# A change to a kernel

A Trainium2 kernel in raw Bass. Each change is traced through the code before it is run; then its result is given, and at the end why.

## The inputs

From the reference program:

~~~python
kernel_name = 'mk_macaron_d2_jaxref_r8_c91a48'
~~~

The reference program's inputs, by name, type and shape:

~~~text
L0_attn_x: float32 [2, 1024, 256]
L0_attn_w_qkv: float32 [6144, 256]
L0_attn_w_out: float32 [256, 2048]
L0_ffn_w_gate_up: float32 [2048, 256]
L0_ffn_w_proj: float32 [256, 1024]
L1_attn_W_Q: float32 [256, 256]
L1_attn_W_K: float32 [256, 256]
L1_attn_W_V: float32 [256, 256]
L1_ffn_gate_w: float32 [8, 256]
L1_ffn_gate_b: float32 [8]
L1_ffn_W1: float32 [8, 128, 256]
L1_ffn_W2: float32 [8, 256, 128]
L1_ffn_W3: float32 [8, 128, 256]
L1_ffn_Ws1: float32 [128, 256]
L1_ffn_Ws2: float32 [256, 128]
L1_ffn_Ws3: float32 [128, 256]
~~~

## The kernel

This version passes the check below. Parts that the changes do not touch are left out, as marked.

~~~python
import math
from collections import namedtuple
import numpy as np
import concourse.bass as bass
from concourse import mybir
from concourse.alu_op_type import AluOpType as ALU
B, S, D = 2, 1024, 256
P = 128
TT = S // P
DC = D // P
HALF = 512
NHALF = S // HALF
TPH = HALF // P
HEADS, HD = 16, 128
PAIRS = HEADS // 2
FF = 4 * D
FT = FF // P
GROUP = 64
NE, EI = 8, 128
# ... lines 20 to 25 left out
def shape_tables():
# ... lines 27 to 40 left out
    xpos = np.stack([x.T for x in (cos * scale, sin * scale, cos * down, sin * down)], 1).astype(f).copy()
# ... lines 42 to 45 left out
    small[:, 1:9] = NE - np.arange(NE)
# ... lines 47 to 51 left out
        self.sem, self.stages, self.per_pair, self.per_head, self.first = sem, stages, per_pair, per_head, first
# ... lines 53 to 65 left out
def build_program(nc, x, w_qkv, w_out, w_gu, w_proj, W_Q, W_K, W_V, gate_w, gate_b, W1, W2, W3, Ws1, Ws2, Ws3,
# ... lines 67 to 70 left out
    AX = mybir.AxisListType.X
# ... lines 72 to 74 left out
    def sb(name, shape, dt):
        n = size_of[dt]
        for s in shape[1:]:
            n *= s
# ... lines 79 to 85 stand in the diff
    x16 = sb("x16", [P, B, DC, NHALF, 2, HALF], fp16)
    wffn_at = place["at"]
    WguT = sb("WguT", [P, DC, 2 * FF], bf16)
    WpT = sb("WpT", [P, FT, D], f32r)
    gwT = sb("gwT", [P, DC, NE], f32)
    gwT_hi = sb("gwT_hi", [P, DC, NE], fp16)
    gwT_lo = sb("gwT_lo", [P, DC, NE], fp16)
    gb = sb("gb", [P, NE], f32)
    stats = sb("stats", [P, B, TT, 6], f32)
    mean = sb("mean", [P, B, TT], f32)
    dev = sb("dev", [P, B, TT], f32)
    ve = sb("ve", [P, B, TT], f32)
    rstd = sb("rstd", [P, B, TT], f32)
    w_sq = sb("w_sq", [P, 4 + SQ_PIECES], f32)
# ... lines 100 to 122 left out
    XN = sb("XN", [P, TT, D], f32)
# ... lines 124 to 131 left out
    rank = small[:, 1:1 + NE]
# ... lines 133 to 150 left out
        for part, groups, at in (("gu", NG_GU, of_gu), ("p", NG_P, of_p)):
# ... lines 152 to 163 left out
    gw_raw = sb("gw_raw", [NE, D], f32)
# ... lines 165 to 207 left out
    w_all = [sb("w_all0", [P, HEADS, D], f32)]
# ... lines 209 to 249 left out
    NLN = len(LN_X)
# ... lines 251 to 346 left out
    with ctx:
# ... lines 348 to 351 left out
        bank = [two_banks[i // 2][:, (i % 2) * HALF:(i % 2 + 1) * HALF] for i in range(8)]
        consts_in = signal("consts_in")
        QUANT = [(0, 0, NG_GU // 2), (0, NG_GU // 2, NG_GU), (1, 0, NG_P)]
        w_in, w_abs, w_bf16, w_sign, w_signed, quant_step = (
# ... lines 356 to 360 left out
        setup_T, setup_copied, setup_copied_v = signal("setup_T"), signal("setup_copied"), signal("setup_copied_v")
# ... lines 362 to 367 left out
        xn_ready = signal("xn_ready", NLN * TT, stages=NLN)
# ... lines 369 to 396 left out
        w_all_in = [signal(f"w_all_in{m}") for m in range(3)]
        w_squared, w_norm_psum, w_norm_made, w_root_made, w_scales = (
            signal(n) for n in ("w_squared", "w_norm_psum", "w_norm_made", "w_root_made", "w_scales"))
# ... lines 400 to 409 left out
        pt_in = [signal(f"pt_in{i}", 0, 2 * 16 * BLOCKS) for i in range(4)]
        pv_done, rinv_done = signal("pv_done", 0, 4 * BLOCKS), signal("rinv_done", 0, BLOCKS)
# ... lines 412 to 422 stand in the diff
               + [(e, c) for e in (3, 4, 5) for c in range(QUARTERS)]
               + [(e, c) for h in range(B) for e in (6, 7, 8) for c in (2 * h, 2 * h + 1)])
# ... lines 425 to 452 left out
        def _(sp):
            for i in range(2):
                sp.dma_start(of_part(raw, i).rearrange("p (r g) k -> p r (g k)", r=FT),
                             w_gu[i * FF:(i + 1) * FF].rearrange("(r p) d -> p r d", p=P)).then_inc(w_in[i].sem, 16)
            sp.dma_start(raw[1][:].rearrange("p (r g) k -> p r (g k)", r=DC),
                         w_proj.rearrange("(r p) h -> p r h", p=P)).then_inc(w_in[2].sem, 16)
            sp.dma_start(ident[:], t_ident).then_inc(consts_in.sem, 16)
            sp.dma_start(small[:], t_small).then_inc(consts_in.sem, 16)
            sp.dma_start(ones_all[:], t_ones).then_inc(consts_in.sem, 16)
            sp.dma_start(l_ones[:], t_ones[0:3]).then_inc(consts_in.sem, 16)
            sp.dma_start(X[:, 0], x[0].rearrange("(t p) d -> p t d", p=P)).then_inc(x_in[0].sem, 16)
            sp.dma_start(gw_raw[:], gate_w).then_inc(consts_in.sem, 16)
            sp.dma_start(gb[:], gate_b.rearrange("(a e) -> a e", a=1).broadcast_to([P, NE])).then_inc(consts_in.sem, 16)
            def load_qkv(n, m):
                sp.dma_start(a_raw[:, m], w_qkv_v[m, n]).then_inc(a_in[m].sem, 16)
            def load_wo(n):
                sp.dma_start(o_raw[:], w_out_v[n]).then_inc(o_in.sem, 16)
            def load_into(k, e):
                to = moe_raw[:, k % 2]
                if e < NE:
# ... lines 473 to 475 left out
                sp.dma_start(to[:, 0, :], w1).then_inc(moe_in[k % 2].sem, 16)
                sp.dma_start(to[:, 1, :], w3).then_inc(moe_in[k % 2].sem, 16)
                sp.dma_start(to[:, 2, :].rearrange("p (c i) -> p c i", c=DC),
                             w2.rearrange("(c p) i -> p c i", p=P)).then_inc(moe_in[k % 2].sem, 16)
            def load_for_norm(k):
                if k >= 2:
                    sp.wait_ge(l_squared.sem, 2 * (k - 1))
# ... lines 483 to 485 left out
                for m, w in enumerate((W_Q, W_K, W_V)):
                    sp.dma_start(moe_raw[:, k % 2, m, :], w[(k - NX) * P:(k - NX + 1) * P]).then_inc(moe_in[k % 2].sem, 16)
            def load_expert(q):
                if q >= 2:
                    sp.wait_ge(mo_wT.sem, 2 * (q - 1))
                else:
                    sp.wait_ge(l_squared.sem, 2 * NX + q + 1)
                load_into(N_NORM_LOADS + q, q % NX)
            load_for_norm(0)
            load_for_norm(1)
            w_all_v = w_qkv.rearrange("(m n p) d -> m p n d", m=3, p=P)
# ... lines 497 to 503 stand in the diff
            for m in range(3):
                load_qkv(0, m)
            load_wo(0)
            for i in range(3):
                sp.wait_ge(w_psum.sem, w_psum.in_head(0, i + 1))
                load_qkv(1, W_ORDER[i])
            for p in range(NP):
                n = p // B
                for z in range(SLOTS):
                    block, cols = z // 4, slice(z % 4 * P, (z % 4 + 1) * P)
                    if z % 4 == 0 and (p or block >= 2):
                        sp.wait_ge(pv_done.sem, pv_done.in_pair(p, 4 * (block - 1)))
                    sp.wait_ge(ph_done.sem, ph_done.in_pair(p, z + 1))
                    sp.dma_start_transpose(out=PT_hi[:, block % 2, :, cols], in_=Ph[:, z % 4, :]).then_inc(pt_in[z % 4].sem, 16)
                    sp.wait_ge(pl_done.sem, pl_done.in_pair(p, z + 1))
                    sp.dma_start_transpose(out=PT_lo[:, block % 2, :, cols], in_=Pl[:, z % 4, :]).then_inc(pt_in[z % 4].sem, 16)
                    if p % B and z in (3, 9, 11) and n + 2 < PAIRS:
                        i = (3, 9, 11).index(z)
                        sp.wait_ge(w_psum.sem, w_psum.in_head(n + 1, i + 1))
                        load_qkv(n + 2, W_ORDER[i])
                    if p % B == 0 and z == 13 and n + 1 < PAIRS:
                        sp.wait_ge(wo_psum.sem, wo_psum.in_head(n, 1))
# ... lines 526 to 535 left out
            sp.wait_ge(x_added.sem, x_added.before(0, 3))
            for m, w in enumerate((W_Q, W_K, W_V)):
                sp.dma_start(r_raw[:, m], w.rearrange("(c p) o -> p c o", p=P)).then_inc(ret_in.sem, 16)
            for q in range(4, 2 * NX):
                load_expert(q)
                if q < 8:
                    sp.dma_start(xpos[:, q - 4], t_xpos[:, q - 4]).then_inc(tables_in.sem, 16)
                if q == 8:
                    sp.dma_start(decay[:], t_decay).then_inc(tables_in.sem, 16)
            for b in range(B):
                dst = out.rearrange("b (h t p) d -> b h p t d", p=P, h=NHALF)[b:b + 1]
                for half in range(NHALF):
                    sp.wait_ge(x_added.sem, x_final(b, NLN, (half + 1) * TPH - 1))
                    sp.dma_start(dst[:, half].rearrange("a p t d -> p (a t) d"),
                                 X[:, b, half * TPH:(half + 1) * TPH, :]).then_inc(x_out.sem, 16)
            sp.wait_ge(x_out.sem, B * NHALF * 16)
        @block.gpsimd
        def _(pool):
            def rsqrt_ln(b, l, half):
                pool.wait_ge(ln_var.sem, ln_var.at(b, NHALF * l + half + 1))
# ... lines 556 to 562 stand in the diff
            signed_scale(0)
            rsqrt_ln(0, 0, 0)
            signed_scale(1)
            signed_scale(2)
            def ffn(f, l):
                def lo(s):
                    pool.wait_ge(h_hi_done.sem, h_hi_done.in_head(f, s + 1))
                    at = (slice(None), s // FT % NHALF, s % FT, slice(None))
                    nc.gpsimd.tensor_tensor(hT_lo[at], ff_h[:, s % 3, :], fl(hT_hi[at]), ALU.subtract).then_inc(h_lo_pool.sem, 1)
                def sum_squares(s):
# ... lines 573 to 579 left out
                    nc.gpsimd.tensor_tensor(sq_sum[:, phase % NHALF, ht % 2, :], sq_sum[:, phase % NHALF, (ht - 1) % 2, :], ff_sq[:, s % 2, :],
                                            ALU.add).then_inc(sq_added.sem, 1)
                def rsqrt_rms(phase):
                    pool.wait_ge(ms_ready.sem, ms_ready.in_head(f, phase + 1))
                    tiles = slice(phase % NHALF * TPH, (phase % NHALF + 1) * TPH)
                    nc.gpsimd.tensor_tensor(inv05[:, tiles], ms4[:, tiles], neg_half[:, tiles], ALU.pow).then_inc(inv_ready.sem, 1)
                rsqrt_ln(0, l, 1)
                for s in range(NS):
# ... lines 588 to 594 left out
                    if phase in (1, 2) and ht == 2:
                        rsqrt_ln(1, l, phase - 1)
                    if phase == 2 and ht == 4:
# ... lines 598 to 604 stand in the diff
                        pool.wait_ge(l_step.sem, 5)
                        nc.gpsimd.tensor_tensor(l_root[:], l_norm[:], neg_half[:, 0:3], ALU.pow).then_inc(l_rooted.sem, 1)
                rsqrt_rms(len(PHASES) - 1)
# ... lines 608 to 612 left out
            def rope_lo(j, c):
                r, k = j // 4, QKO[j % 4]
                cols = slice(k % 2 * HALF, (k % 2 + 1) * HALF)
                pool.wait_ge(qk_hi.sem, c(qk_hi, j + 1))
                nc.gpsimd.tensor_tensor(QK_lo[:, r, k // 2, cols], rp_q[:, j % 2, :], QK_hi[:, r, k // 2, cols],
                                        ALU.subtract).then_inc(qk_lo.sem, 1)
            def attention_pair(body, base):
# ... lines 620 to 623 left out
                def probs_lo(z, d):
                    k = ((base + d) * SLOTS + z) % 3
                    pool.wait_ge(ph_done.sem, of(ph_done, z + 1, d))
                    nc.gpsimd.tensor_tensor(Pl[:, z % 4, :], Pm[:, k, :], Ph[:, z % 4, :], ALU.subtract).then_inc(pl_done.sem, 1)
# ... lines 628 to 666 left out
            def experts(m, l):
                rsqrt_ln(1, l, 0)
                rsqrt_ln(1, l, 1)
                for i, (e, c) in enumerate(UPS):
                    slot = (m * NX + e) % LAG
                    pool.wait_ge(mo_hi_done.sem, mo_hi_done.in_head(m, i + 1))
                    nc.gpsimd.tensor_tensor(mT_lo[:, slot, c, :], mo_h[:, i % 2, :], mT_hi[:, slot, c, :],
                                            ALU.subtract).then_inc(mo_lo_done.sem, 1)
# ... lines 675 to 677 left out
            def rotation(b, groups):
                for g in groups:
# ... lines 680 to 682 left out
                    nc.gpsimd.tensor_tensor(rot[:, g % 2, 0, :], rot[:, g % 2, 0, :], rot[:, g % 2, 1, :], ALU.subtract).then_inc(r_even.sem, 1)
                    for n, (which, chunk) in enumerate(((2, 1), (0, 0))):
                        pool.wait_ge(r_qhi.sem, r_qhi.at(b, 2 * g + n + 1))
                        nc.gpsimd.tensor_tensor(rq_lo[:, m, chunk, cols], rot[:, g % 2, which, :], fl(rq_hi[:, m, chunk, cols]),
                                                ALU.subtract).then_inc(r_qlo.sem, 1)
            def retention(b, l):
# ... lines 689 to 692 left out
                for i, (nh, mt, c0) in enumerate(RET_STEPS):
                    pool.wait_ge(r_athi.sem, r_athi.at(b, i + 1))
                    nc.gpsimd.tensor_tensor(at_lo[:, mt, c0:], ra_[:, i % 4, c0:], fl(at_hi[:, mt, c0:]),
                                            ALU.subtract).then_inc(r_atlo.sem, 1)
# ... lines 697 to 707 left out
        def _(act):
            copy = ACT.Copy
# ... lines 710 to 714 left out
            def bf16_of(i):
                nc.scalar.activation(of_part(q_w, i), of_part(raw, i), copy).then_inc(w_bf16[i].sem, 1)
# ... lines 717 to 722 left out
            def ln_hi_part(b, l, half, c, src):
                act.wait_ge(xT_psum.sem, xT_psum.at(b, l * LN_GROUPS + half * DC + c + 1))
                nc.scalar.activation(x16[:, b, c, half, 0, :], src, copy).then_inc(xT_hi_done.sem, 1)
            def ln_hi(b, l, half):
                for c in range(DC):
                    ln_hi_part(b, l, half, c, bank[6 + c])
            act.wait_ge(consts_in.sem, 96)
# ... lines 730 to 742 stand in the diff
            def down_weights(i):
# ... lines 744 to 752 stand in the diff
                    act.wait_ge(gate_ready.sem, gate_ready.in_head(f, s + 1))
                    if s >= 2:
                        act.wait_ge(h_ready.sem, h_ready.in_head(f, s - 1))
                    nc.scalar.activation(ff_s[:, s % 2, :], bank[2 * (s % 2)], ACT.Silu).then_inc(silu_done.sem, 1)
                def hi(s):
                    act.wait_ge(h_ready.sem, h_ready.in_head(f, s + 1))
                    nc.scalar.activation(hT_hi[:, s // FT % NHALF, s % FT, :], ff_h[:, s % 3, :], copy).then_inc(h_hi_done.sem, 1)
                def square(s):
# ... lines 761 to 766 left out
                    nc.scalar.activation(to, ff_h[:, s % 3, :], ACT.Square).then_inc(h_sq_done.sem, 1)
                for s in range(NS):
# ... lines 769 to 772 left out
                        square(s - 1)
                    if phase == 0 and ht == 3:
# ... lines 775 to 782 stand in the diff
                        ln_hi(0, l + 1, ht // 4)
                hi(NS - 1)
# ... lines 785 to 791 left out
            def weights_hi(m, src, ready):
                act.wait_ge(w_psum.sem, ready)
                act.wait_ge(w_scales.sem, N_SCALES)
                nc.scalar.activation(aT_hi[:, m].rearrange("p c o -> p (c o)"), src, copy,
                                     scale=w_inv[:, m:m + 1]).then_inc(w_hi_done.sem, 1)
            def values_hi(k, i, src, ready):
                act.wait_ge(v_psum.sem, ready)
                nc.scalar.activation(V_hi[:, k, 2 * i:2 * i + 2, :].rearrange("p t o -> p (t o)"), src, copy).then_inc(v_hi_done.sem, 1)
            def rope_shift_step(j, src, ready):
                act.wait_ge(qk_psum.sem, ready)
                nc.scalar.activation(rp_s[0:64, j % 2, :], src[64:128, :], copy).then_inc(rope_shift.sem, 1)
                nc.scalar.activation(rp_s[64:128, j % 2, :], src[0:64, :], copy).then_inc(rope_shift.sem, 1)
            def rope_hi(j, summed, order=QKO):
                r, k = j // 4, order[j % 4]
                act.wait_ge(rope_sum.sem, summed)
                nc.scalar.activation(QK_hi[:, r, k // 2, k % 2 * HALF:(k % 2 + 1) * HALF], rp_q[:, j % 2, :],
                                     copy).then_inc(qk_hi.sem, 1)
            def attention_pair(body, base):
# ... lines 810 to 813 left out
                def exponentials(z):
# ... lines 815 to 820 left out
                    nc.scalar.activation(Pm[:, k, :], two_banks[z % 2][:], ACT.Exp, bias=nbias[:, z:z + 1],
                                         scale=s_scale[:], accum_out=rsum[:, z:z + 1]).then_inc(exp_done.sem, 1)
                def probs_hi(z):
# ... lines 824 to 828 left out
                    nc.scalar.activation(Ph[:, z % 4, :], Pm[:, (base * SLOTS + z) % 3, :], copy).then_inc(ph_done.sem, 1)
                def out_hi(w, d):
# ... lines 831 to 835 left out
                    nc.scalar.activation(O_hi[:], bank[4 + w % 2], copy).then_inc(o_hi_done.sem, 1)
                def norm_squares(k):
                    act.wait_ge(moe_in[k % 2].sem, 48 * (k // 2 + 1))
                    raw = moe_raw[:, k % 2]
                    if k < NX:
                        nc.scalar.activation(raw[:, 0:2, :], raw[:, 0:2, :], ACT.Square, accum_out=l_sq[:, 0, k:k + 1]).then_inc(l_squared.sem, 1)
                        nc.scalar.activation(raw[:, 2, :], raw[:, 2, :], ACT.Square, accum_out=l_sq[:, 1, k:k + 1]).then_inc(l_squared.sem, 1)
                    else:
                        nc.scalar.activation(raw, raw, ACT.Square, accum_out=l_sq_r[:, k - NX:k - NX + 1]).then_inc(l_squared.sem, 1)
# ... lines 845 to 956 left out
            def rotation(b, groups):
                for g in groups:
                    m, half = RET_QK[g]
                    for n, (which, chunk, sig) in enumerate(((2, 1, r_odd), (0, 0, r_even))):
                        act.wait_ge(sig.sem, sig.at(b, g + 1))
                        nc.scalar.activation(rq_hi[:, m, chunk, half * HALF:(half + 1) * HALF], rot[:, g % 2, which, :],
                                             copy).then_inc(r_qhi.sem, 1)
            def retention(b, l):
                def v_hi(t):
                    act.wait_ge(r_v_ready.sem, r_v_ready.at(b, t + 1))
                    nc.scalar.activation(rv_hi[:, t, :], bank[4 + t % 4][:, 0:D], copy).then_inc(r_vhi.sem, 1)
# ... lines 968 to 974 left out
                for i, (nh, mt, c0) in enumerate(RET_STEPS):
# ... lines 976 to 978 left out
                    nc.scalar.activation(at_hi[:, mt, c0:], ra_[:, i % 4, c0:], copy).then_inc(r_athi.sem, 1)
# ... lines 980 to 996 left out
        def _(dve):
            nc.disable_value_cache = True
            def ln_statistics(b, l, t):
                if l:
                    dve.wait_ge(x_added.sem, x_final(b, l, t))
                nc.vector.bn_stats(stats[:, b, t, :], X[:, b, t, :]).then_inc(ln_stats.sem, 1)
            def ln_variance(b, l, half):
                step = [(NHALF * l + half) * N_LN_STEPS]
                tiles = slice(half * TPH, (half + 1) * TPH)
# ... lines 1006 to 1011 left out
                mean_, dev_, ve_ = (x[:, b, tiles] for x in (mean, dev, ve))
                dve.wait_ge(ln_stats.sem, ln_stats.at(b, l * TT + (half + 1) * TPH))
                done(nc.vector.tensor_tensor(mean_, mean_e, mean_o, ALU.add))
                done(nc.vector.tensor_tensor(dev_, mean_e, mean_o, ALU.subtract))
                done(nc.vector.tensor_tensor(ve_, m2_e, m2_o, ALU.add))
# ... lines 1017 to 1019 left out
                done(nc.vector.tensor_scalar(ve_, ve_, 1.0 / D, LN_EPS, ALU.mult, ALU.add))
                joined()
                nc.vector.tensor_tensor(ve_, ve_, dev_, ALU.add).then_inc(ln_var.sem, 1)
# ... lines 1023 to 1030 stand in the diff
            def ln_lo(b, l, half):
                for c in range(DC):
                    ln_lo_part(b, l, half, c, bank[6 + c])
            def part(i, n, q):
                if n:
                    dve.wait_ge(quant_step[i].sem, n)
                return of_part(q, i)
            def over_groups(q):
                return q.unsqueeze(2).broadcast_to([P, q.shape[1], GROUP])
            for i in range(len(QUANT)):
                dve.wait_ge(w_abs[i].sem, 1)
                nc.vector.tensor_reduce(part(i, 0, q_sum), part(i, 0, q_abs), AX, ALU.add).then_inc(quant_step[i].sem, 1)
            for i in range(len(QUANT)):
                nc.vector.tensor_scalar(part(i, 0, q_scale), part(i, 1, q_sum), 1.0 / GROUP, None, ALU.mult).then_inc(quant_step[i].sem, 1)
            for i in range(len(QUANT)):
                nc.vector.tensor_scalar(part(i, 0, q_scale2), part(i, 2, q_scale), 1e-8, None, ALU.max).then_inc(quant_step[i].sem, 1)
            for i in range(len(QUANT)):
                nc.vector.tensor_scalar(part(i, 0, q_thr), part(i, 3, q_scale2), 0.5 + 1 / 512, None, ALU.mult).then_inc(quant_step[i].sem, 1)
            def mask(i):
                nc.vector.tensor_tensor(part(i, 0, q_mask), part(i, 0, q_abs), over_groups(part(i, 4, q_thr)),
                                        ALU.is_gt).then_inc(quant_step[i].sem, 1)
            def quantised(i):
                dve.wait_ge(w_signed[i].sem, 1)
                nc.vector.tensor_tensor(part(i, 0, q_what), part(i, 5, q_mask), part(i, 0, q_sign), ALU.mult).then_inc(quant_step[i].sem, 1)
            def difference(i):
                dve.wait_ge(w_bf16[i].sem, 1)
                nc.vector.tensor_tensor(part(i, 0, q_diff), part(i, 6, q_what), part(i, 0, q_w), ALU.subtract).then_inc(quant_step[i].sem, 1)
            def straight_through(i):
                nc.vector.tensor_tensor(part(i, 0, q_out), part(i, 0, q_w), part(i, 7, q_diff), ALU.add).then_inc(quant_step[i].sem, 1)
# ... lines 1060 to 1065 left out
            ln_normalise(0, 0, 0)
            for i in range(2):
# ... lines 1068 to 1081 stand in the diff
            def scales():
                dve.wait_ge(w_root_made.sem, 1)
                nc.vector.tensor_scalar(w_pow[:].bitcast(i32), w_root[:].bitcast(i32), 0x7F800000, None,
# ... lines 1085 to 1092 left out
            def gate_weights_split():
                nc.vector.tensor_scalar(gwT_hi[:], gwT[:], w_inv[:, 3:4], None, ALU.mult).then_inc(gw_split.sem, 1)
                dve.wait_ge(gw_split.sem, 1)
                nc.vector.scalar_tensor_tensor(gwT_lo[:], gwT[:], w_inv[:, 3:4], gwT_hi[:], ALU.mult, ALU.subtract).then_inc(gw_split.sem, 1)
            def late_norm_sums():
                dve.wait_ge(l_squared.sem, N_SQUARES)
                nc.vector.tensor_reduce(l_sum[:, 0:2], l_sq[:], AX, ALU.add).then_inc(l_step.sem, 1)
                nc.vector.tensor_tensor(l_sum[:, 2:3], l_sq_r[:, 0:1], l_sq_r[:, 1:2], ALU.add).then_inc(l_step.sem, 1)
            def late_norm_maximum():
                dve.wait_ge(l_psum.sem, 1)
                nc.vector.tensor_reduce(l_max[:], bank[6][0:3, 0:P], AX, ALU.max).then_inc(l_step.sem, 1)
                dve.wait_ge(l_step.sem, 3)
                nc.vector.tensor_scalar(l_diag[:], ident[0:3, 0:3], l_max[:], None, ALU.mult).then_inc(l_step.sem, 1)
# ... lines 1106 to 1122 left out
            def expert_weights_lo(q):
                dve.wait_ge(mo_whi.sem, 2 * q + 1)
                nc.vector.scalar_tensor_tensor(w13_lo[q % LAG][:].rearrange("p a c i -> p (a c i)"), bank[6], l_inv[:, 0:1],
                                               w13_hi[q % LAG][:].rearrange("p a c i -> p (a c i)"), ALU.mult,
                                               ALU.subtract).then_inc(mo_wlo.sem, 1)
                dve.wait_ge(mo_whi.sem, 2 * q + 2)
                nc.vector.scalar_tensor_tensor(w2_lo[q % LAG][:], bank[7][:, 0:D], l_inv[:, 1:2], w2_hi[q % LAG][:],
                                               ALU.mult, ALU.subtract).then_inc(mo_wlo.sem, 1)
            def ffn(f, l):
# ... lines 1132 to 1141 left out
                def lo(s):
                    dve.wait_ge(h_hi_done.sem, h_hi_done.in_head(f, s + 1))
                    at = (slice(None), s // FT % NHALF, s % FT, slice(None))
                    nc.vector.tensor_tensor(hT_lo[at], ff_h[:, s % 3, :], fl(hT_hi[at]), ALU.subtract).then_inc(h_lo_done.sem, 1)
                def mean_squares(phase):
                    dve.wait_ge(sq_psum.sem, sq_psum.in_head(f, phase + 1))
                    tiles = slice(phase % NHALF * TPH, (phase % NHALF + 1) * TPH)
                    nc.vector.tensor_scalar(ms4[:, tiles], bank[5][:, D:D + TPH], 4.0 / FF, 4 * RMS_EPS, ALU.mult, ALU.add).then_inc(ms_ready.sem, 1)
                def add(phase, j):
# ... lines 1151 to 1155 left out
                    nc.vector.scalar_tensor_tensor(X[:, b, t, :], src[:, 0:D], inv05[:, t:t + 1], X[:, b, t, :],
                                                   ALU.mult, ALU.add).then_inc(x_added.sem, 1)
                    ln_statistics(b, l + 1, t)
                ln_variance(0, l, 1)
                for s in range(NS):
# ... lines 1161 to 1164 left out
                    if phase:
                        if ht == SQUARES_AFTER:
                            mean_squares(phase - 1)
                        if ht in (4, 5, 7):
                            add(phase - 1, (4, 5, 7).index(ht))
                    if phase > 1 and ht == 1:
                        add(phase - 2, 3)
                    if phase == 0 and ht == 0:
                        ln_normalise(0, l, 1)
                    if phase == 0 and ht == 3:
                        ln_lo(0, l, 1)
                    if phase in (1, 2):
# ... lines 1177 to 1180 left out
                        if ht == 6:
                            ln_lo(1, l, phase - 1)
# ... lines 1183 to 1186 left out
                    if phase == 3:
                        if ht == 1:
                            ln_variance(0, l + 1, 1)
                        if ht == 3:
                            ln_lo(0, l + 1, 0)
                        if ht == 4:
                            ln_normalise(0, l + 1, 1)
                        if ht == 7:
                            ln_lo(0, l + 1, 1)
# ... lines 1196 to 1198 left out
                        ln_statistics(1, 0, phase * TPH + (1, 2, 4, 5).index(ht))
                    if f == 0 and phase == 0 and ht < 4:
# ... lines 1201 to 1212 stand in the diff
                    if f == 1 and phase == 0 and ht == 7:
                        late_norm_sums()
# ... lines 1215 to 1222 left out
                add(len(PHASES) - 2, 3)
# ... lines 1224 to 1229 left out
                for j in range(TPH):
                    add(len(PHASES) - 1, j)
                    if f and j == 1:
                        expert_weights_lo(1)
            def weights_lo(m, src, ready):
                dve.wait_ge(w_hi_done.sem, ready)
                nc.vector.scalar_tensor_tensor(aT_lo[:, m].rearrange("p c o -> p (c o)"), src, w_inv[:, m:m + 1],
                                               aT_hi[:, m].rearrange("p c o -> p (c o)"), ALU.mult,
                                               ALU.subtract).then_inc(w_lo_done.sem, 1)
            def values_lo(k, i, src, ready):
                dve.wait_ge(v_hi_done.sem, ready)
                to, of = (x[:, k, 2 * i:2 * i + 2, :].rearrange("p t o -> p (t o)") for x in (V_lo, V_hi))
                nc.vector.tensor_tensor(to, src, of, ALU.subtract).then_inc(v_lo_done.sem, 1)
# ... lines 1243 to 1246 left out
            def rope_add(j, src, c):
                dve.wait_ge(rope_cos_done.sem, c(rope_cos_done, j + 1))
                dve.wait_ge(rope_b.sem, c(rope_b, j + 1))
                nc.vector.tensor_tensor(rp_q[:, j % 2, :], src, rp_b[:, j % 2, :], ALU.add).then_inc(rope_sum.sem, 1)
            def attention_pair(body, base):
# ... lines 1252 to 1255 left out
                def maximum(z):
                    dve.wait_ge(s_ready.sem, of(s_ready, z + 1))
                    nc.vector.tensor_reduce(nmax[:, z:z + 1], two_banks[z % 2][:], AX, ALU.max, negate=True).then_inc(max_done.sem, 1)
                    dve.wait_ge(max_done.sem, of(max_done, z + 1))
                    nc.vector.tensor_scalar(nbias[:, z:z + 1], nmax[:, z:z + 1], s_scale[:], P_EXP * math.log(2.0),
                                            ALU.mult, ALU.add).then_inc(bias_done.sem, 1)
# ... lines 1262 to 1264 left out
                def out_lo(w, d):
                    dve.wait_ge(o_hi_done.sem, of(o_hi_done, w + 1, d))
                    nc.vector.tensor_tensor(O_lo[:], bank[4 + w % 2], fl(O_hi[:]), ALU.subtract).then_inc(o_lo_done.sem, 1)
# ... lines 1268 to 1319 left out
            def attention():
                def pre(sig, i):
                    return sig.in_pair(0, i)
                def rope_lo(j):
                    k = PRE_QKO[j]
                    part = (slice(None), 0, k // 2, slice(k % 2 * HALF, (k % 2 + 1) * HALF))
# ... lines 1326 to 1398 left out
            def experts(m, l):
# ... lines 1400 to 1406 left out
                def add(n):
# ... lines 1408 to 1491 left out
            def retention(b, l):
                def v_lo(t):
                    dve.wait_ge(r_vhi.sem, r_vhi.at(b, t + 1))
                    nc.vector.tensor_tensor(rv_lo[:, t, :], bank[4 + t % 4][:, 0:D], fl(rv_hi[:, t, :]), ALU.subtract).then_inc(r_vlo.sem, 1)
# ... lines 1496 to 1505 left out
                def add(t):
                    dve.wait_ge(r_out.sem, r_out.at(b, t + 1))
                    nc.vector.scalar_tensor_tensor(X[:, b, t, :], bank[MIX_BANK[b][t]][:, 0:D], l_back[:, 2:3], X[:, b, t, :],
                                                   ALU.mult, ALU.add).then_inc(x_added.sem, 1)
# ... lines 1510 to 1519 left out
                for i in range(RS):
# ... lines 1521 to 1523 left out
                    if i == SCORES_FIRST - 1:
                        for t in range(TPH):
                            add(t)
                    if i == SCORES_LN + 1:
                        ln_lo(of_x, l_next, 0)
                ln_lo(of_x, l_next, 1)
                if b < B - 1:
                    rotation(b + 1, (0, 1))
                for t in range(TPH, TT):
                    add(t)
# ... lines 1534 to 1546 left out
        def _(pe):
# ... lines 1548 to 1552 left out
            def transpose_part(b, l, half, c, to):
                for j in range(TPH):
                    t = half * TPH + j
                    if c == 0:
                        pe.wait_ge(xn_ready.sem, xn_ready.at(b, l * TT + t + 1))
                    last = nc.tensor.transpose(to[:, j * P:(j + 1) * P], XN[:, t, c * P:(c + 1) * P], ident[:])
                last.then_inc(xT_psum.sem, 1)
            def transpose_x(b, l, half):
                for c in range(DC):
                    transpose_part(b, l, half, c, bank[6 + c])
            pe.wait_ge(consts_in.sem, 96)
            for c in range(DC):
                last = nc.tensor.transpose(bank[2][:, c * NE:(c + 1) * NE], gw_raw[:, c * P:(c + 1) * P], ident[0:NE, 0:NE])
            last.then_inc(setup_T.sem, 1)
            transpose_x(0, 0, 0)
            pe.wait_ge(identb_made.sem, 1)
            for i, (c, r0) in enumerate(SETUP_GU):
                pe.wait_ge(quant_step[r0 // FT].sem, N_QUANT)
                if i >= 4:
                    pe.wait_ge(setup_copied.sem, 1 + i - 3)
                for j in range(4):
                    src = q_out[0][:, (r0 + j) * 4 + 2 * c:(r0 + j) * 4 + 2 * c + 2, :].rearrange("p g k -> p (g k)")
                    last = nc.tensor.transpose(bank[SETUP_BANK[i % 4]].bitcast(bf16)[:, j * P:(j + 1) * P], src, identb[:])
                last.then_inc(setup_T.sem, 1)
            def down_weights(i):
# ... lines 1578 to 1586 stand in the diff
                    src = q_out[1][:, g0:g0 + 2, :].rearrange("p g k -> p (g k)")
                    last = nc.tensor.transpose(bank[4 + i % 2].bitcast(bf16)[:, j * P:(j + 1) * P], src, identb[:])
                last.then_inc(setup_T.sem, 1)
            def x_ready(b, l, half):
# ... lines 1591 to 1597 stand in the diff
                    phase, ht = s // FT, s % FT
                    b, half = PHASES[phase]
                    if ht == 0:
# ... lines 1601 to 1606 stand in the diff
                            w = WguT[:, c, o + ht * P:o + (ht + 1) * P]
                            nc.tensor.matmul(to, w, x16[:, b, c, half, 0, :], start=c == 0, stop=False)
                            last = nc.tensor.matmul(to, w, x16[:, b, c, half, 1, :], start=False, stop=c == DC - 1)
# ... lines 1610 to 1618 left out
                def down(phase, j):
                    n, half, rows = phase * TPH + j, phase % NHALF, slice(j * P, (j + 1) * P)
# ... lines 1621 to 1639 left out
                for s in range(NS):
# ... lines 1641 to 1645 left out
                        transpose_x(0, l, 1)
                    if f == 0 and s in WP_AFTER:
                        down_weights(WP_AFTER[s])
# ... lines 1649 to 1664 stand in the diff
                        transpose_x(0, l + 1, 1)
                    if (f, phase, ht) == (1, 1, 0):
                        pe.wait_ge(l_step.sem, 2)
                        nc.tensor.transpose(bank[6][0:3, 0:P], l_sum[:], ident[:]).then_inc(l_psum.sem, 1)
# ... lines 1669 to 1691 left out
            def weights(m, to):
                for c in range(DC):
                    for r in range(2):
                        last = nc.tensor.transpose(to[:, (c * 2 + r) * P:(c * 2 + r + 1) * P],
                                                   a_raw[:, m, r, c * P:(c + 1) * P], ident[:])
                last.then_inc(w_psum.sem, 1)
            def project(b, j, to, order=QKO):
                r, m, half = j // 4, order[j % 4] // 2, order[j % 4] % 2
                head = slice(r * HD, (r + 1) * HD)
# ... lines 1701 to 1704 left out
            def values(b, i, to):
                for t in (2 * i, 2 * i + 1):
                    half, rows = t // TPH, slice(t % TPH * P, (t % TPH + 1) * P)
# ... lines 1708 to 1711 left out
            def attention_pair(body, base):
# ... lines 1713 to 1795 left out
                for s in range(SLOTS if has_slots(body) else TAIL):
                    if has_slots(body):
                        scores_of(s)
                    part, d = pv_part(s)
# ... lines 1800 to 2036 left out
~~~

## The check

Each version is built for the chip and then run in the instruction-level simulator with its race detector on. The run must end, and the outputs must be finite and agree with the reference within bounds. A version can fail by a data race, a semaphore race, a deadlock, NaN or inf, wrong values, a read of memory that it has not written, or a refusal by the build. The simulator fills memory that was never written with NaN and refuses most reads of bytes that still belong to an earlier tile.

## Change 1, to the kernel above

~~~diff
--- before.py
+++ after.py
@@ -79,7 +79,7 @@
         t = nc.alloc_sbuf_tensor_at(name, list(shape), dt, offset=place["at"])
         place["at"] += -(-n // 32) * 32
         return t
-    SQ_PIECES = 4
+    SQ_PIECES = 8
     ident = sb("ident", [P, P], f32)
     small = sb("small", [P, 32], f32)
     X = sb("X", [P, B, TT, D], f32)
@@ -412,11 +412,13 @@
         o_hi_done, o_lo_done = signal("o_hi_done", 0, BLOCKS), signal("o_lo_done", 0, BLOCKS)
         op_psum = signal("op_psum", 0, 8)
         SETUP_GU = [(c, r0) for r0 in range(0, 2 * FT, 4) for c in range(DC)]
-        SETUP_BANK = [0, 1, 3, 4]
+        SETUP_BANK = [2, 3, 4, 5]
+        GU_BY_V = (5, 7)
         N_GU = len(SETUP_GU)
         N_WP = FT // 2
+        N_GU_ACT, N_GU_V = N_GU - len(GU_BY_V), len(GU_BY_V)
         WP_AFTER = {4: 0, 5: 1, 6: 2, 7: 3}
-        N_SETUP_ACT, N_SETUP_V = 1 + N_GU + N_WP // 2, N_WP // 2
+        N_SETUP_ACT, N_SETUP_V = 1 + N_GU_ACT + N_WP // 2, N_GU_V + N_WP // 2
         N_ROUTER = 20
         LN_GROUPS = NHALF * DC
         UPS = ([(0, 0), (1, 0), (0, 1), (1, 1), (2, 0), (2, 1), (0, 2), (1, 2), (2, 2), (0, 3), (1, 3), (2, 3)]
@@ -497,7 +499,7 @@
             for m in range(3):
                 sp.dma_start(w_all[m][:], w_all_v[m]).then_inc(w_all_in[m].sem, 16)
             sp.dma_start(X[:, 1], x[1].rearrange("(t p) d -> p t d", p=P)).then_inc(x_in[1].sem, 16)
-            sp.wait_ge(w_squared.sem, 3 + SQ_PIECES)
+            sp.wait_ge(w_squared.sem, 2 + SQ_PIECES)
             sp.wait_ge(setup_copied.sem, N_SETUP_ACT)
             sp.wait_ge(setup_copied_v.sem, N_SETUP_V)
             sp.dma_start(rope[:], t_rope).then_inc(rope_in.sem, 16)
@@ -556,7 +558,8 @@
                 tiles = slice(half * TPH, (half + 1) * TPH)
                 nc.gpsimd.tensor_tensor(rstd[:, b, tiles], ve[:, b, tiles], neg_half[:, tiles], ALU.pow).then_inc(ln_rstd.sem, 1)
             def signed_scale(i):
-                pool.wait_ge(quant_step[i].sem, 3)
+                for part in quant_step:
+                    pool.wait_ge(part.sem, 4)
                 pool.wait_ge(w_sign[i].sem, 1)
                 sign, scale = of_part(q_sign, i), of_part(q_scale2, i)
                 nc.gpsimd.tensor_tensor(sign, sign, scale.unsqueeze(2).broadcast_to([P, scale.shape[1], GROUP]), ALU.mult).then_inc(w_signed[i].sem, 1)
@@ -598,7 +601,7 @@
                         rsqrt_ln(0, l + 1, 0)
                     if phase == 3 and ht == 2:
                         rsqrt_ln(0, l + 1, 1)
-                    if (f, phase, ht) == (0, 2, 5):
+                    if (f, phase, ht) == (0, 3, 1):
                         pool.wait_ge(w_norm_made.sem, 1)
                         nc.gpsimd.tensor_tensor(w_root[:], w_norm[:], neg_half[:, 0:4], ALU.pow).then_inc(w_root_made.sem, 1)
                     if (f, phase, ht) == (1, 1, 4):
@@ -730,13 +733,14 @@
             nc.scalar.activation(identb[:], ident[:], copy).then_inc(identb_made.sem, 1)
             act.wait_ge(setup_T.sem, 1)
             nc.scalar.activation(gwT[:].rearrange("p c e -> p (c e)"), bank[2][:, 0:DC * NE], copy).then_inc(setup_copied.sem, 1)
+            act.wait_ge(w_all_in[0].sem, 16)
+            nc.scalar.activation(w_all[0][:], w_all[0][:], ACT.Square, accum_out=w_sq[:, 0:1]).then_inc(w_squared.sem, 1)
             ln_hi(0, 0, 0)
-            for m in range(2):
-                act.wait_ge(w_all_in[m].sem, 16)
-                nc.scalar.activation(w_all[m][:], w_all[m][:], ACT.Square, accum_out=w_sq[:, m:m + 1]).then_inc(w_squared.sem, 1)
             act.wait_ge(setup_copied.sem, 1)
             nc.scalar.activation(gwT_hi[:], gwT[:], ACT.Square, accum_out=w_sq[:, 3:4]).then_inc(w_squared.sem, 1)
             for i, (c, r0) in enumerate(SETUP_GU):
+                if i in GU_BY_V:
+                    continue
                 act.wait_ge(setup_T.sem, 1 + i + 1)
                 nc.scalar.activation(WguT[:, c, r0 * P:(r0 + 4) * P], bank[SETUP_BANK[i % 4]].bitcast(bf16)[:, 0:HALF],
                                      copy).then_inc(setup_copied.sem, 1)
@@ -744,9 +748,10 @@
                 act.wait_ge(setup_T.sem, 1 + N_GU + i + 1)
                 nc.scalar.activation(WpT[:, 2 * i:2 * i + 2, :].rearrange("p a d -> p (a d)"), bank[4 + i % 2].bitcast(bf16)[:, 0:HALF],
                                      copy).then_inc(setup_copied.sem, 1)
-            def value_weights_squared(piece):
-                act.wait_ge(w_all_in[2].sem, 16)
-                part = w_all[2][:, piece * HEADS // SQ_PIECES:(piece + 1) * HEADS // SQ_PIECES, :]
+            def weights_squared(piece):
+                m, heads = 1 + piece // 4, slice(piece % 4 * HEADS // 4, (piece % 4 + 1) * HEADS // 4)
+                act.wait_ge(w_all_in[m].sem, 16)
+                part = w_all[m][:, heads, :]
                 nc.scalar.activation(part, part, ACT.Square, accum_out=w_sq[:, 4 + piece:5 + piece]).then_inc(w_squared.sem, 1)
             def ffn(f, l):
                 def silu(s):
@@ -775,8 +780,8 @@
                         ln_hi(0, l, 1)
                     if f == 0 and s - 1 in WP_AFTER and WP_AFTER[s - 1] % 2:
                         down_weights(WP_AFTER[s - 1])
-                    if f == 0 and phase == 1 and ht in (2, 3, 4, 5):
-                        value_weights_squared(ht - 2)
+                    if f == 0 and phase in (1, 2) and ht in (2, 3, 4, 5):
+                        weights_squared(4 * (phase - 1) + ht - 2)
                     if phase in (1, 2) and ht == 6:
                         ln_hi(1, l, phase - 1)
                     if phase == 3 and ht in (3, 7):
@@ -1023,8 +1028,8 @@
             def ln_normalise(b, l, half, tiles=range(TPH)):
                 dve.wait_ge(ln_rstd.sem, ln_rstd.at(b, NHALF * l + half + 1))
                 for t in (half * TPH + j for j in tiles):
-                    nc.vector.tensor_scalar(XN[:, t, :], X[:, b, t, :], mean[:, b, t:t + 1], rstd[:, b, t:t + 1],
-                                            ALU.subtract, ALU.mult).then_inc(xn_ready.sem, 1)
+                    nc.vector.scalar_tensor_tensor(XN[:, t, :], X[:, b, t, :], mean[:, b, t:t + 1], rstd[:, b, t:t + 1].broadcast_to([P, D]),
+                                                   ALU.subtract, ALU.mult).then_inc(xn_ready.sem, 1)
             def ln_lo_part(b, l, half, c, src):
                 dve.wait_ge(xT_hi_done.sem, xT_hi_done.at(b, l * LN_GROUPS + half * DC + c + 1))
                 nc.vector.tensor_tensor(x16[:, b, c, half, 1, :], src, x16[:, b, c, half, 0, :], ALU.subtract).then_inc(xT_done.sem, 1)
@@ -1068,14 +1073,19 @@
                 quantised(i)
                 difference(i)
                 straight_through(i)
-            ln_lo(0, 0, 0)
+                if i == 0:
+                    ln_lo(0, 0, 0)
+            for i in GU_BY_V:
+                c, r0 = SETUP_GU[i]
+                dve.wait_ge(setup_T.sem, 1 + i + 1)
+                nc.vector.tensor_copy(WguT[:, c, r0 * P:(r0 + 4) * P], bank[SETUP_BANK[i % 4]].bitcast(bf16)[:, 0:HALF]).then_inc(setup_copied_v.sem, 1)
             def down_weights(i):
                 dve.wait_ge(setup_T.sem, 1 + N_GU + i + 1)
                 nc.vector.tensor_copy(WpT[:, 2 * i:2 * i + 2, :].rearrange("p a d -> p (a d)"),
                                       bank[4 + i % 2].bitcast(bf16)[:, 0:HALF]).then_inc(setup_copied_v.sem, 1)
             def norm_sums():
-                dve.wait_ge(w_squared.sem, 3 + SQ_PIECES)
-                nc.vector.tensor_reduce(w_sq[:, 2:3], w_sq[:, 4:], AX, ALU.add).then_inc(w_squared.sem, 1)
+                dve.wait_ge(w_squared.sem, 2 + SQ_PIECES)
+                nc.vector.tensor_reduce(w_sq[:, 1:3], w_sq[:, 4:].rearrange("p (m k) -> p m k", m=2), AX, ALU.add).then_inc(w_squared.sem, 1)
             def norm_guarded():
                 dve.wait_ge(w_norm_psum.sem, 1)
                 nc.vector.tensor_scalar(w_norm[:], bank[7][:, 0:4], 1e-30, None, ALU.max).then_inc(w_norm_made.sem, 1)
@@ -1201,12 +1211,11 @@
                         (mask, quantised, difference, straight_through)[ht](2)
                     if f == 0 and s - 1 in WP_AFTER and WP_AFTER[s - 1] % 2 == 0:
                         down_weights(WP_AFTER[s - 1])
-                    if f == 0 and phase == 2:
-                        if ht == 0:
-                            norm_sums()
-                        if ht == 3:
-                            norm_guarded()
-                    if f == 0 and phase == 3 and ht == 2:
+                    if f == 0 and phase == 2 and ht == 7:
+                        norm_sums()
+                    if f == 0 and phase == 3 and ht == 1:
+                        norm_guarded()
+                    if f == 0 and phase == 3 and ht == 4:
                         scales()
                     if f == 0 and phase == 3 and ht == 5:
                         gate_weights_split()
@@ -1578,9 +1587,9 @@
                 if i == 0:
                     pe.wait_ge(quant_step[2].sem, N_QUANT)
                 elif i == 2:
-                    pe.wait_ge(setup_copied_v.sem, 1)
+                    pe.wait_ge(setup_copied_v.sem, N_GU_V + 1)
                 elif i == 3:
-                    pe.wait_ge(setup_copied.sem, 1 + N_GU + 1)
+                    pe.wait_ge(setup_copied.sem, 1 + N_GU_ACT + 1)
                 for j in range(4):
                     ht, r = 2 * i + j // 2, j % 2
                     g0 = r * (FF // GROUP) + ht * 2
@@ -1591,7 +1600,8 @@
                 pe.wait_ge(xT_done.sem, xT_done.at(b, l * LN_GROUPS + DC * (half + 1)))
             def ffn(f, l):
                 if f == 0:
-                    pe.wait_ge(setup_copied.sem, 1 + N_GU)
+                    pe.wait_ge(setup_copied.sem, 1 + 5)
+                    pe.wait_ge(setup_copied_v.sem, 1)
                 else:
                     pe.wait_ge(exp_done.sem, exp_done.in_pair(NP - 1, SLOTS))
                 def up(s):
@@ -1601,6 +1611,9 @@
                         x_ready(b, l, half)
                     if s >= 2:
                         pe.wait_ge(h_ready.sem, h_ready.in_head(f, s - 1))
+                    if (f, s) == (0, 4):
+                        pe.wait_ge(setup_copied.sem, 1 + N_GU_ACT)
+                        pe.wait_ge(setup_copied_v.sem, N_GU_V)
                     for o, sig in ((0, gate_ready), (FF, up_ready)):
                         to = bank[2 * (s % 2) + (o > 0)]
                         for c in range(DC):
@@ -1649,16 +1662,16 @@
                     if (f, s) == (0, FT):
                         pe.wait_ge(setup_copied.sem, N_SETUP_ACT)
                         pe.wait_ge(setup_copied_v.sem, N_SETUP_V)
-                    if (f, phase, ht) == (0, 2, 2):
-                        pe.wait_ge(w_squared.sem, 4 + SQ_PIECES)
+                    if (f, phase, ht) == (0, 3, 0):
+                        pe.wait_ge(w_squared.sem, 3 + SQ_PIECES)
                         nc.tensor.matmul(bank[7][:, 0:4], ones_all[:], w_sq[:, 0:4], start=True, stop=True).then_inc(w_norm_psum.sem, 1)
                     if phase in (1, 2) and ht == 5:
                         if f and phase == 1:
                             pe.wait_ge(l_step.sem, 5)
-                        if not f and phase == 2:
-                            pe.wait_ge(w_norm_made.sem, 1)
                         transpose_x(1, l, phase - 1)
                     if phase == 3 and ht == 2:
+                        if f == 0:
+                            pe.wait_ge(w_norm_made.sem, 1)
                         transpose_x(0, l + 1, 0)
                     if phase == 3 and ht == 6:
                         x_ready(0, l + 1, 0)
~~~

### Trace

1. Hunks in order.
- SQ_PIECES 4 to 8: `w_sq` grows from 8 to 12 fp32 columns.
- SETUP_BANK [0,1,3,4] to [2,3,4,5]; GU_BY_V = (5,7); copy totals split into N_GU_ACT = 6 and N_GU_V = 2.
- SP: `w_squared` wait becomes 2+8 = 10.
- Pool `signed_scale`: waits for all three `quant_step` at 4.
- Pool: w_root pow moves from (0,2,5) to (0,3,1).
- ACT: square of `w_all[0]` goes before `ln_hi(0,0,0)`; `w_all[1]` leaves setup; copies 5 and 7 are skipped.
- ACT: `weights_squared`, eight pieces over `w_all[1]` and `w_all[2]`, phases 1 and 2.
- DVE `ln_normalise`: scalar_tensor_tensor with broadcast rstd.
- DVE setup: `ln_lo(0,0,0)` after i == 0; two WguT copies; two-row `norm_sums`.
- DVE ffn: norm_sums (2,7), norm_guarded (3,1), scales (3,4).
- PE: down_weights waits, ffn entry waits, extra waits at s == 4, norm matmul at (3,0), w_norm_made wait at (3,2).

2. Square counts. ACT gives one for `w_all[0]`, one for gwT, eight for the pieces: 10. SP and norm_sums wait for 10; norm_sums makes 11; PE waits 3+8 = 11. Piece 0 is m=1, heads 0:4, column 4; piece 3 is m=1, heads 12:16, column 7; piece 7 is m=2, heads 12:16, column 11. The view `w_sq[:, 4:]` as (m=2, k=4) reduces into columns 1:3. Columns 0 and 3 come from the setup squares. All four columns are written before the matmul reads them. The growth is 16 bytes in a slot rounded to 32, so space is no issue. Where `w_all[1]` lives is in lines left out; its longer life cannot be checked.

3. Quantisation. DVE performs sums, scale, scale2, thr for every i before any wait on Pool, so each `quant_step` reaches 4 without Pool. `signed_scale(0)` passes; no cycle. Later increments only raise values that wait_ge accepts.

4. ln_normalise computes (X - mean) * rstd, with mean a [P,1] pointer and rstd as a [P,256] step-0 input. Both inputs are SBUF from partition 0, so the start-quadrant hazard of the Trainium skill's VectorE page does not arise. The values match the old form.

5. PE setup transposes. `SETUP_GU` has 8 entries: (0,0),(1,0),(0,4),(1,4),(0,8),(1,8),(0,12),(1,12). Banks for i = 0..7: 2,3,4,5,2,3,4,5. Reuse: i=4 waits `setup_copied` 2 (copy 0), i=5 waits 3 (copy 1), i=6 waits 4 (copy 2), i=7 waits 5 (copy 3). ACT copies 0,1,2,3,4,6 reach 2,3,4,5,6,7, so the index formula still holds for the reused banks.

6. First use of each bank. Does anything live in banks 2 to 5 before i = 0? PE earlier runs `nc.tensor.transpose(bank[2][:, c * NE:(c + 1) * NE], gw_raw...)`, incrementing `setup_T` to 1. ACT reads it: `act.wait_ge(setup_T.sem, 1)`, then the activation `gwT <- bank[2][:, 0:DC * NE]`, incrementing `setup_copied` to 1. These are bytes 0..63 of bank 2. Transpose i = 0 writes `bank[2].bitcast(bf16)[:, j*P:(j+1)*P]`, j = 0..3, bytes 0..1023. The same bytes overlap. The old list skipped bank 2 for setup.

7. Which wait orders ACT's read before that write? PE between them: `transpose_x(0,0,0)` waits `xn_ready`; then `identb_made` 1; then `quant_step[0]` at N_QUANT (8, from straight_through). For i = 0 the `if i >= 4` guard is not taken, so `setup_copied` is not waited on. `identb_made` is incremented by the ACT instruction in front of the gwT copy, so it says nothing about the copy. `xn_ready` comes from DVE after `ln_rstd` from Pool.

8. Could `quant_step[0]` = 8 carry the order indirectly? Its chain needs `w_abs[0]`, `w_signed[0]` (Pool, from `w_sign[0]` and quant steps) and `w_bf16[0]`. The ACT lines from `ln_hi_part` through the setup copies are all printed, and none of them increments those three; nor does the printed part between the identity copy and the gwT copy. For i = 0 they must come in ACT's instructions before. The new `ln_lo(0,0,0)` on DVE does wait on ACT's `ln_hi`, which follows the gwT copy, but it stands after `straight_through(0)`, so the increment to 8 precedes it. It orders `quant_step[1]`, which PE first waits on at i = 4. Lines 1060 to 1065 on DVE are left out; nothing printed suggests a `setup_copied` wait there. The suspicion stays open: PE write of bank 2 against ACT read of bank 2, unordered. The Trainium skill's PSUM page makes two engines on one bank and quadrant a collision, besides the overwrite.

9. Deadlock around DVE copies. DVE waits setup_T 7 for i = 5; PE i = 5 needs quant_step[1] = 8, issued earlier by DVE, and copy 1 by ACT, which needs `w_all_in[0]`, `xT_psum` and setup_T. DMA of `w_all[0]` follows unguarded loads. No cycle.

10. ffn entry. `setup_copied` 6 means copies 0..4; v 1 means copy 5. Up steps 0..3 use rows r0 = 0 and 8, i = 0,1,4,5: present. Step 4 waits for 7 and 2, giving i = 2,3,6,7. Up(1) writes banks 2 and 3, last read by copies 4 and 5: released. down_weights uses banks 4 and 5, freed by copies 6 and 7. down_weights(2) waits v 3 (DVE copy of WpT 0), down_weights(3) waits 8 (ACT copy of WpT 1): right counts.

11. Norm matmul at (3,0) in bank 7. Its wait of 11 follows DVE norm_sums at (2,7), after `ln_lo(1, l, 1)` at ht 6, which follows ACT's ln_hi. Reads of bank 7 are over. The next transpose at (3,2) waits `w_norm_made`, after norm_guarded at (3,1). Pool's pow at (3,1) and scales at (3,4) follow in order. Closed.

12. Weighing: counts, bank reuse and the later norm chain close. The bank 2 reuse at i = 0 has no ordering edge on any printed line. The gwT copy probably finishes early in practice, so values may survive, but a detector working from ordering edges should report the pair. Expected: a data race on PSUM bank 2.

Verdict before the run: it fails with a data race (chance of passing: 14 in 100).

### Result

The version failed with a data race.

~~~text
PsumBankConflict: PSUM bank conflict (core 0): PE WRITE(banks1) and the earlier Activation READ(banks1) both use PSUM bank 2, partitions 0-31, and nothing orders them: the earlier instruction is Activation instruction #11 and engine PE is only synchronized with Activation instructions through #10.
Prior Instruction I-3201 : ACT Activation wait:S[setup_T]>=1 out=[dt.float32@gwT_55_set:[[16, 128], [1, 16]]] in=[dt.float32@banks1_set:[[1024, 128], [1, 16]], 0, 1, 0] func=ActivationFunctionType.Copy  update:S[setup_copied]++1
Current Instruction I-12216 :  PE Matmult wait:S[quant_step0]>=8 out=[dt.bfloat16@banks1_set:[[2048, 128], [1, 128]]] in=[dt.bfloat16@identb_65_set:[[128, 128], [1, 128]], dt.bfloat16@q_out_gu_107_set:[[4096, 128], [1, 128]]] start_tensor_calc=True stop_tensor_calc=True is_transpose=True tile_size=(128, 128) tile_position=(0, 0) 
~~~

## Trying a fix

Steps 6 and 7 found this: Activation instruction #11 is the gwT copy from bank 2, while PE is synchronized only through #10 when the first SETUP_GU transpose writes there. PE must wait for `setup_copied` 1 before the loop; banks 3 to 5 show no such earlier reader.

~~~diff
--- before.py
+++ after.py
@@ -1576,4 +1576,5 @@
             transpose_x(0, 0, 0)
             pe.wait_ge(identb_made.sem, 1)
+            pe.wait_ge(setup_copied.sem, 1)
             for i, (c, r0) in enumerate(SETUP_GU):
                 pe.wait_ge(quant_step[r0 // FT].sem, N_QUANT)
~~~

The gwT copy itself raises `setup_copied` to 1, so the wait orders its read of bank 2 before the transpose. It needs only `setup_T` 1, which PE raised earlier, so no cycle arises, and all later increments of that semaphore on printed lines come from the same engine. The remaining risk is a second fault hidden by the first, chiefly the place of `w_all[1]`, now read until phase 1 ends. A pass is the likelier outcome. Chance of passing: 80 in 100.

The patched version passed the check.

The run confirms that waiting for `setup_copied` 1 removes the conflict and that no second fault shows; the patched version was not run on a chip. The patch cures the fault and gives up only overlap of the gwT copy with the transposes i = 0 to 3. The same wait under `i == 0` inside the loop would serve. "It needs only `setup_T` 1" omits ACT's earlier `act.wait_ge(consts_in.sem, 96)`, which PE also passes first. It also leaves out the ACT instructions in front of the copy, some of whose lines are left out; that they close no cycle with the new wait is shown by the run, which ended, and not by the printed lines.

## Why change 1 failed

The deciding rule is the detector's, and the Trainium skill's PSUM page agrees: a ScalarE read and a TensorE write on one bank and quadrant need an order. Before the change, `SETUP_BANK = [0, 1, 3, 4]` kept the setup loop off the gate bank, and ffn waited for `1 + N_GU` before `up` reached it. On a chip, if the two overlap, the run could end with error 1004 and with wrong gate weights; this was not run.

The trace in hindsight. The forecast was right. Steps 6 and 7 decided it, and both hold. Recounted: the read covers bytes 0 to 63 and the write 0 to 1023; ACT's copies reach 2 to 7; the down-weight waits are 3 and 8; the square waits are 10 and 11. Step 8 left the race open because it rested on left-out DVE lines and on unseen places of the ACT increments; the message settles that no such order exists. Step 2 could not place `w_all[1]`; the patched version keeps its longer life and passed. Its reason for "space is no issue" does not hold: the old 32 bytes of `w_sq` filled their slot exactly, so 48 bytes take a slot of 64, which is 32 bytes more per partition. That this fits is shown by the patched version, which was built and passed.

To carry over. When a rotation of PSUM banks is renumbered, list what last used each newly included bank and find the wait that orders that use, when another engine made it, before the first trip's write, since a reuse guard such as `if i >= 4` leaves the first trips uncovered.
